# Re-spacing of the weight-unpack pieces through the first group's front stages, and a later residual total in the closing DVE turn

A Trainium2 kernel in raw Bass, reviewed for correctness before it was run.

## The reference

~~~python
import numpy as np
import jax
import jax.numpy as jnp
def _softmax(x, axis=-1):
    return jax.nn.softmax(x, axis=axis)
def _gelu(x):
    return jax.nn.gelu(x, approximate=True)
def _silu(x):
    return jax.nn.silu(x)
def _sigmoid(x):
    return jax.nn.sigmoid(x)
def _layernorm(x, axis=-1, eps=1e-05):
    m = jnp.mean(x, axis=axis, keepdims=True)
    v = jnp.var(x, axis=axis, keepdims=True)
    return (x - m) / jnp.sqrt(v + eps)
def _scatter_add(tgt, idx, src, axis=0):
    return tgt.at[idx].add(src)
def _segment_sum(src, seg, n):
    return jax.ops.segment_sum(src, seg, n)
kernel_name = 'mk_decoder_postln_d1_seqx_r8_f940e2'
def setup_inputs(seed: int=0):
    np.random.seed(seed)
    _w = jnp.asarray
    def _rec_inputs():
        import jax
        import jax.numpy as jnp
        _rk = jax.random.key(seed)
        x = -0.0002928 + 1 * jax.random.normal(jax.random.fold_in(_rk, 1), (16, 128, 256), jnp.float32)
        _lenS = 128 - jax.random.randint(jax.random.fold_in(_rk, 7), (16,), 0, max(1, 128 // 4) + 1, jnp.int32)
        _lenS2 = 128 - jax.random.randint(jax.random.fold_in(_rk, 8), (16,), 0, max(1, 128 // 4) + 1, jnp.int32)
        fside_S2_0 = -0.00337071 + 1.01897 * jax.random.normal(jax.random.fold_in(_rk, 11), (128,), jnp.float32)
        _ctx_2048P = jax.random.normal(jax.random.fold_in(_rk, 12), (16, 16, 256), jnp.float32)
        _ctx_2048c = jax.random.dirichlet(jax.random.fold_in(_rk, 512), 0.3 * jnp.ones((16,), jnp.float32), (16, 128))
        _ctx_2048t = jnp.einsum('bsk,bkd->bsd', _ctx_2048c, _ctx_2048P)
        _ctx_2048t = _ctx_2048t * jax.lax.rsqrt(jnp.mean(jnp.square(_ctx_2048t)) + 1e-12) * 0.953939
        ctx_2048 = 0.000675642 + 1.00031 * (_ctx_2048t + 0.3 * jax.random.normal(jax.random.fold_in(_rk, 612), (16, 128, 256), jnp.float32))
        return (x, fside_S2_0, ctx_2048)
    x, fside_S2_0, ctx_2048 = _rec_inputs()
    def _L0_attn_setup():
        import jax, jax.numpy as jnp
        import numpy as np
        H = 16
        CHUNK = 64
        EPS = 1e-05
        def _forward(x, wq, wk, wv, wo, fq1_w, fq1_b, fq2_w, fq2_b, fk1_w, fk1_b, fk2_w, fk2_b, norm_w):
            B, L, D = x.shape
            dk = D // H
            def proj(w):
                return (x @ w.T).reshape(B, L, H, dk).transpose(0, 2, 1, 3)
            q, k, v = (proj(wq), proj(wk), proj(wv))
            q = (q @ fq1_w.T + fq1_b) * (q @ fq2_w.T + fq2_b)
            k = (k @ fk1_w.T + fk1_b) * (k @ fk2_w.T + fk2_b)
            scale = dk ** (-0.5)
            n = L // CHUNK
            qc = q.reshape(B, H, n, CHUNK, dk) * scale
            kc = k.reshape(B, H, n, CHUNK, dk)
            vc = v.reshape(B, H, n, CHUNK, dk)
            kv = jnp.einsum('bhncd,bhnce->bhnde', kc, vc)
            kv = jnp.cumsum(kv, axis=2)
            kv = jnp.concatenate([jnp.zeros_like(kv[:, :, :1]), kv[:, :, :-1]], axis=2)
            inter = jnp.einsum('bhncd,bhnde->bhnce', qc, kv)
            s = jnp.einsum('bhncd,bhnmd->bhncm', qc, kc)
            mask = jnp.tril(jnp.ones((CHUNK, CHUNK), bool))
            s = jnp.where(mask, s, 0.0)
            intra = jnp.einsum('bhncm,bhnmd->bhncd', s, vc)
            o = (inter + intra).reshape(B, H, L, dk)
            o = o * jax.lax.rsqrt(jnp.mean(o * o, axis=-1, keepdims=True) + EPS) * norm_w
            o = o.transpose(0, 2, 1, 3).reshape(B, L, D)
            return o @ wo.T
        key = jax.random.key(seed)
        ks = jax.random.split(key, 16)
        B, L, D = (2, 512, 256)
        dk = D // H
        g = 2 ** (-2.5)
        def xav(k, n):
            lim = g * np.sqrt(6.0 / (2 * n))
            return jax.random.uniform(k, (n, n), jnp.float32, -lim, lim)
        return {'x': jax.random.normal(ks[0], (B, L, D), jnp.float32), 'wq': xav(ks[1], D), 'wk': xav(ks[2], D), 'wv': xav(ks[3], D), 'wo': xav(ks[4], D), 'fq1_w': xav(ks[5], dk), 'fq1_b': jnp.zeros((dk,), jnp.float32), 'fq2_w': xav(ks[6], dk), 'fq2_b': jnp.zeros((dk,), jnp.float32), 'fk1_w': xav(ks[7], dk), 'fk1_b': jnp.zeros((dk,), jnp.float32), 'fk2_w': xav(ks[8], dk), 'fk2_b': jnp.zeros((dk,), jnp.float32), 'norm_w': jnp.ones((dk,), jnp.float32)}
    _L0_attn_all = _L0_attn_setup()
    _L0_attn_in = {k: v for k, v in _L0_attn_all.items() if k in ('wq', 'wk', 'wv', 'wo', 'fq1_w', 'fq1_b', 'fq2_w', 'fq2_b', 'fk1_w', 'fk1_b', 'fk2_w', 'fk2_b', 'norm_w')}
    del _L0_attn_all
    def _L0_xattn_setup():
        import jax, jax.numpy as jnp
        import numpy as np
        key = jax.random.key(seed)
        ks = jax.random.split(key, 5)
        B, D, L, NH = (2, 128, 256, 8)
        H = D // NH
        return {'v': jax.random.normal(ks[0], (B, D, L), jnp.float32), 'k': jax.random.normal(ks[1], (H, L), jnp.float32) * 0.1, 'bias': jax.random.normal(ks[2], (D,), jnp.float32), 'x1': jax.random.normal(ks[3], (B, D, L), jnp.float32), 'x2': jax.random.normal(ks[4], (B, D, L), jnp.float32), 'num_heads': NH}
    _L0_xattn_all = _L0_xattn_setup()
    _L0_xattn_in = {k: v for k, v in _L0_xattn_all.items() if k in ('k',)}
    del _L0_xattn_all
    def _L0_ffn_setup():
        import jax, jax.numpy as jnp
        import numpy as np
        BLOCK_SIZE = 32
        HIDDEN_SIZE = 256
        MLP_DIM = 2048
        NVFP4_LUT = jnp.array([0.0, 0.5, 1.0, 1.5, 2.0, 3.0, 4.0, 6.0, 0.0, -0.5, -1.0, -1.5, -2.0, -3.0, -4.0, -6.0], dtype=jnp.float32)
        def dequant_nvfp4(W_packed, scales, block=BLOCK_SIZE):
            N = W_packed.shape[0]
            low = W_packed & 15
            high = W_packed >> 4 & 15
            idx = jnp.stack([low, high], axis=-1).reshape(N, -1)
            vals = NVFP4_LUT[idx]
            K = vals.shape[1]
            vals = vals.reshape(N, K // block, block) * scales[:, :, None]
            return vals.reshape(N, K)
        key = jax.random.key(seed)
        ks = jax.random.split(key, 7)
        x = jax.random.normal(ks[0], (4, 32, HIDDEN_SIZE), dtype=jnp.float32)
        gate_W_packed = jax.random.randint(ks[1], (MLP_DIM, HIDDEN_SIZE // 2), 0, 32, dtype=jnp.int32)
        gate_scales = jax.random.uniform(ks[2], (MLP_DIM, HIDDEN_SIZE // BLOCK_SIZE), dtype=jnp.float32) * 0.1 + 0.001
        up_W_packed = jax.random.randint(ks[3], (MLP_DIM, HIDDEN_SIZE // 2), 0, 32, dtype=jnp.int32)
        up_scales = jax.random.uniform(ks[4], (MLP_DIM, HIDDEN_SIZE // BLOCK_SIZE), dtype=jnp.float32) * 0.1 + 0.001
        down_W_packed = jax.random.randint(ks[5], (HIDDEN_SIZE, MLP_DIM // 2), 0, 32, dtype=jnp.int32)
        down_scales = jax.random.uniform(ks[6], (HIDDEN_SIZE, MLP_DIM // BLOCK_SIZE), dtype=jnp.float32) * 0.1 + 0.001
        return {'x': x, 'gate_W_packed': gate_W_packed, 'gate_scales': gate_scales, 'up_W_packed': up_W_packed, 'up_scales': up_scales, 'down_W_packed': down_W_packed, 'down_scales': down_scales}
    _L0_ffn_all = _L0_ffn_setup()
    _L0_ffn_in = {k: v for k, v in _L0_ffn_all.items() if k in ('gate_W_packed', 'gate_scales', 'up_W_packed', 'up_scales', 'down_W_packed', 'down_scales')}
    del _L0_ffn_all
    return {'x': x, 'fside_S2_0': fside_S2_0, 'ctx_2048': ctx_2048, 'L0_attn_wq': _L0_attn_in['wq'], 'L0_attn_wk': _L0_attn_in['wk'], 'L0_attn_wv': _L0_attn_in['wv'], 'L0_attn_wo': _L0_attn_in['wo'], 'L0_attn_fq1_w': _L0_attn_in['fq1_w'], 'L0_attn_fq1_b': _L0_attn_in['fq1_b'], 'L0_attn_fq2_w': _L0_attn_in['fq2_w'], 'L0_attn_fq2_b': _L0_attn_in['fq2_b'], 'L0_attn_fk1_w': _L0_attn_in['fk1_w'], 'L0_attn_fk1_b': _L0_attn_in['fk1_b'], 'L0_attn_fk2_w': _L0_attn_in['fk2_w'], 'L0_attn_fk2_b': _L0_attn_in['fk2_b'], 'L0_attn_norm_w': _L0_attn_in['norm_w'], 'L0_xattn_k': _L0_xattn_in['k'], 'L0_ffn_gate_W_packed': _L0_ffn_in['gate_W_packed'], 'L0_ffn_gate_scales': _L0_ffn_in['gate_scales'], 'L0_ffn_up_W_packed': _L0_ffn_in['up_W_packed'], 'L0_ffn_up_scales': _L0_ffn_in['up_scales'], 'L0_ffn_down_W_packed': _L0_ffn_in['down_W_packed'], 'L0_ffn_down_scales': _L0_ffn_in['down_scales']}
def reference(x, fside_S2_0, ctx_2048, L0_attn_wq, L0_attn_wk, L0_attn_wv, L0_attn_wo, L0_attn_fq1_w, L0_attn_fq1_b, L0_attn_fq2_w, L0_attn_fq2_b, L0_attn_fk1_w, L0_attn_fk1_b, L0_attn_fk2_w, L0_attn_fk2_b, L0_attn_norm_w, L0_xattn_k, L0_ffn_gate_W_packed, L0_ffn_gate_scales, L0_ffn_up_W_packed, L0_ffn_up_scales, L0_ffn_down_W_packed, L0_ffn_down_scales):
    import jax
    import jax.numpy as jnp
    def _L0_attn_ref(x, wq, wk, wv, wo, fq1_w, fq1_b, fq2_w, fq2_b, fk1_w, fk1_b, fk2_w, fk2_b, norm_w):
        import jax, jax.numpy as jnp
        import numpy as np
        H = 16
        CHUNK = 64
        EPS = 1e-05
        def _forward(x, wq, wk, wv, wo, fq1_w, fq1_b, fq2_w, fq2_b, fk1_w, fk1_b, fk2_w, fk2_b, norm_w):
            B, L, D = x.shape
            dk = D // H
            def proj(w):
                return (x @ w.T).reshape(B, L, H, dk).transpose(0, 2, 1, 3)
            q, k, v = (proj(wq), proj(wk), proj(wv))
            q = (q @ fq1_w.T + fq1_b) * (q @ fq2_w.T + fq2_b)
            k = (k @ fk1_w.T + fk1_b) * (k @ fk2_w.T + fk2_b)
            scale = dk ** (-0.5)
            n = L // CHUNK
            qc = q.reshape(B, H, n, CHUNK, dk) * scale
            kc = k.reshape(B, H, n, CHUNK, dk)
            vc = v.reshape(B, H, n, CHUNK, dk)
            kv = jnp.einsum('bhncd,bhnce->bhnde', kc, vc)
            kv = jnp.cumsum(kv, axis=2)
            kv = jnp.concatenate([jnp.zeros_like(kv[:, :, :1]), kv[:, :, :-1]], axis=2)
            inter = jnp.einsum('bhncd,bhnde->bhnce', qc, kv)
            s = jnp.einsum('bhncd,bhnmd->bhncm', qc, kc)
            mask = jnp.tril(jnp.ones((CHUNK, CHUNK), bool))
            s = jnp.where(mask, s, 0.0)
            intra = jnp.einsum('bhncm,bhnmd->bhncd', s, vc)
            o = (inter + intra).reshape(B, H, L, dk)
            o = o * jax.lax.rsqrt(jnp.mean(o * o, axis=-1, keepdims=True) + EPS) * norm_w
            o = o.transpose(0, 2, 1, 3).reshape(B, L, D)
            return o @ wo.T
        return _forward(x, wq, wk, wv, wo, fq1_w, fq1_b, fq2_w, fq2_b, fk1_w, fk1_b, fk2_w, fk2_b, norm_w)
    def _L0_xattn_ref(v, k, bias, x1, x2, num_heads):
        import jax, jax.numpy as jnp
        import numpy as np
        B, D, L = v.shape
        H = D // num_heads
        fft_size = 2 * L
        vr = v.reshape(B, H, num_heads, L)
        x1r = x1.reshape(B, H, num_heads, L)
        x2r = x2.reshape(B, H, num_heads, L)
        kv = vr[:, :, :, None, :] * x2r[:, :, None, :, :]
        k_f = jnp.fft.rfft(k.astype(jnp.float32), n=fft_size)
        y = jnp.fft.irfft(jnp.fft.rfft(kv, n=fft_size) * k_f[None, :, None, None, :], n=fft_size)[..., :L]
        skip = bias.astype(jnp.float32).reshape(H, num_heads)[None, :, :, None, None]
        y = y + kv * skip
        out = jnp.einsum('bhijl,bhil->bhjl', y, x1r)
        return out.reshape(B, D, L)
    def _L0_ffn_ref(x, gate_W_packed, gate_scales, up_W_packed, up_scales, down_W_packed, down_scales):
        import jax, jax.numpy as jnp
        import numpy as np
        BLOCK_SIZE = 32
        HIDDEN_SIZE = 256
        MLP_DIM = 2048
        NVFP4_LUT = jnp.array([0.0, 0.5, 1.0, 1.5, 2.0, 3.0, 4.0, 6.0, 0.0, -0.5, -1.0, -1.5, -2.0, -3.0, -4.0, -6.0], dtype=jnp.float32)
        def dequant_nvfp4(W_packed, scales, block=BLOCK_SIZE):
            N = W_packed.shape[0]
            low = W_packed & 15
            high = W_packed >> 4 & 15
            idx = jnp.stack([low, high], axis=-1).reshape(N, -1)
            vals = NVFP4_LUT[idx]
            K = vals.shape[1]
            vals = vals.reshape(N, K // block, block) * scales[:, :, None]
            return vals.reshape(N, K)
        B, S, H = x.shape
        xt = x.reshape(B * S, H)
        Wg = dequant_nvfp4(gate_W_packed, gate_scales)
        Wu = dequant_nvfp4(up_W_packed, up_scales)
        Wd = dequant_nvfp4(down_W_packed, down_scales)
        gate = jnp.einsum('th,nh->tn', xt, Wg)
        up = jnp.einsum('th,nh->tn', xt, Wu)
        gelu = jnp.tanh(0.7978845608028654 * (gate + 0.044715 * gate ** 3)) * gate * 0.5 + gate * 0.5
        inter = gelu * up
        out = jnp.einsum('tn,hn->th', inter, Wd)
        return out.reshape(B, S, H)
    x = _layernorm(x + _L0_attn_ref(x, L0_attn_wq, L0_attn_wk, L0_attn_wv, L0_attn_wo, L0_attn_fq1_w, L0_attn_fq1_b, L0_attn_fq2_w, L0_attn_fq2_b, L0_attn_fk1_w, L0_attn_fk1_b, L0_attn_fk2_w, L0_attn_fk2_b, L0_attn_norm_w), axis=-1)
    x = _layernorm(x + _L0_xattn_ref(x, L0_xattn_k, fside_S2_0, ctx_2048, ctx_2048, 8), axis=-1)
    x = _layernorm(x + _L0_ffn_ref(x, L0_ffn_gate_W_packed, L0_ffn_gate_scales, L0_ffn_up_W_packed, L0_ffn_up_scales, L0_ffn_down_W_packed, L0_ffn_down_scales), axis=-1)
    return x
_drawn_inputs = setup_inputs
def setup_inputs(seed=0):
    import zlib
    import numpy as np
    out = dict(_drawn_inputs(seed))
    spreads = {'L0_attn_fq1_b': (0.0, 0.646),
     'L0_attn_fq2_b': (0.0, 0.615),
     'L0_attn_fk1_b': (0.0, 0.565),
     'L0_attn_fk2_b': (0.0, 0.736),
     'L0_attn_norm_w': (1.0, 0.6)}
    factors = {'L0_attn_wq': 8.0,
     'L0_attn_wk': 6.078,
     'L0_attn_wv': 4.17,
     'L0_attn_wo': 4.151,
     'L0_attn_fq1_w': 7.123,
     'L0_attn_fq2_w': 8.0,
     'L0_attn_fk1_w': 8.0,
     'L0_attn_fk2_w': 5.656}
    for name, (base, spread) in spreads.items():
        noise = np.random.default_rng([zlib.crc32(name.encode()), seed]).standard_normal(out[name].shape)
        drawn = base * np.exp(spread * noise) if base else spread * noise
        out[name] = jnp.asarray(drawn.astype(out[name].dtype))
    for name, factor in factors.items():
        out[name] = (out[name] * factor).astype(out[name].dtype)
    return out
~~~

## The kernel before

This version passed the check below.

Parts that the change does not touch are left out, as marked.

~~~python
import concourse.bass as bass
from concourse import mybir
from contextlib import ExitStack
F32 = mybir.dt.float32
F32R = mybir.dt.float32r
I32 = mybir.dt.int32
ALU = mybir.AluOpType
ACT = mybir.ActivationFunctionType
AX = mybir.AxisListType
P = 128
B, S, D = 16, 128, 256
H, DK = 16, 16
NB = 4
G = B // NB
T = NB * S
KT = D // P
HT = 8
CH, CI = 16, 8
F = 2048
NT = F // P
QC = 256
NQ = F // QC
LN_EPS = 1e-5
RMS_EPS = 1e-5
STEPS = 10
def count(eng, sem, per_group, g, k):
    value = per_group * g + k
    if isinstance(value, int) and value <= 0:
        return
    eng.wait_ge(sem, value)
def nothing(*_):
    pass
def decoder_layer(nc, x, xT, ctx, ctxT, wq, wk, wvT, woT, fT, bias, skip, toep,
# ... lines 34 to 39 left out
    with ExitStack() as stack:
        def sb(name, shape, dt=F32):
            return stack.enter_context(nc.sbuf_tensor(name, shape, dt))
        def sem(name):
            return stack.enter_context(nc.semaphore(name))
# ... lines 45 to 62 left out
        ctxT_sb = sb("ctxT_sb", [P, KT, T])
        res_sb = ctxT_sb[:].rearrange("p k (b t) -> p (k b t)", b=NB).rearrange("p (b f) -> p b f", f=D)
        gate_q = sb("gate_q", [P, 2, T])
        sc_sb = gate_q[:].rearrange("p n (h c) -> p n h c", c=P)
# ... lines 67 to 79 left out
        mv = sb("mv", [P, 3, NB, 2])
        x2_sb = sb("x2_sb", [P, NB, D])
        qbd = sb("qbd", [P, 4, T])
        kv_sb = qbd[:, 0:2, :]
        z_sb = qbd[:, 2:4, :]
        psum = [stack.enter_context(nc.psum_tensor(f"bank{i}", [P, T], F32)) for i in range(8)]
        fb = psum[0:4]
        gate_ps, up_ps = psum[4], psum[5]
        down_ps = psum[6:8]
        skip_ps = x2T_ps = psum[4:6]
        def sems(*names):
            return [sem(n) for n in names]
        ld_fold, ld_wo, ld_toep, ld_small, ld_xT, ld_x, ld_ctxT, ld_ctx, stored = sems(
            "ld_fold", "ld_wo", "ld_toep", "ld_small", "ld_xT", "ld_x", "ld_ctxT", "ld_ctx", "stored")
        ld_w = sems("ld_w_even", "ld_w_odd")
        fold_mm, proj_mm, v_mm, s_mm, o_mm, ms_mm, rT_mm, wo_mm, x1T_mm = sems(
            "fold_mm", "proj_mm", "v_mm", "s_mm", "o_mm", "ms_mm", "rT_mm", "wo_mm", "x1T_mm")
        y_mm, cT_mm, skip_mm, x2T_mm, gate_mm, up_mm, down_mm = sems(
            "y_mm", "cT_mm", "skip_mm", "x2T_mm", "gate_mm", "up_mm", "down_mm")
        fold_ready, q2_ready, v_ready, sq_ready, wide_ready, rT_ready, x1T_ready = sems(
            "fold_ready", "q2_ready", "v_ready", "sq_ready", "wide_ready", "rT_ready", "x1T_ready")
        x2hi_ready, gelu_ready, ihi_ready, relu_ready, whi_ready = sems(
            "x2hi_ready", "gelu_ready", "ihi_ready", "relu_ready", "whi_ready")
        dve_const, bd_ready, qk_ready, qbd_ready, sm_ready, on_ready, z_ready, conv_ready = sems(
            "dve_const", "bd_ready", "qk_ready", "qbd_ready", "sm_ready", "on_ready", "z_ready", "conv_ready")
        ms_ready, newton_step, rms_ready, half_ready, sk_ready, x2lo_ready, inter_ready, ilo_ready = sems(
            "ms_ready", "newton_step", "rms_ready", "half_ready", "sk_ready", "x2lo_ready", "inter_ready", "ilo_ready")
        code_ready, sign_ready, scale_ready, sum4_ready, wlo_ready = sems(
            "code_ready", "sign_ready", "scale_ready", "sum4_ready", "wlo_ready")
        y_ready, st_ready, mv_ready, ve_ready, ln_ready = (
            sems(*[f"{n}{i}" for i in (1, 2, 3)]) for n in ("y_ready", "st_ready", "mv_ready", "ve_ready", "ln_ready"))
        x1_ready, x2_ready, res_ready = ln_ready
        filled, const_ready, pool_mask, kv_ready, prod_ready, sum6_ready, deq_ready = sems(
            "filled", "const_ready", "pool_mask", "kv_ready", "prod_ready", "sum6_ready", "deq_ready")
        rstd_ready = sems("rstd_ready1", "rstd_ready2", "rstd_ready3")
        raw_w = sb("raw_w", [P, 2, QC], I32)
        raw_s = sb("raw_s", [P, 2, QC])
        code = sb("code", [P, 3, QC], I32)
        sgn_scale = sb("sgn_scale", [P, 3, QC])
        relu4 = sb("relu4", [P, 2, QC])
        relu6 = sb("relu6", [P, 2, QC])
        weight = sb("weight", [P, 2, QC])
        x2T_hi = sb("x2T_hi", [P, 2, T], F32R)
        x2T_lo = sb("x2T_lo", [P, 2, T], F32R)
        inter = sb("inter", [P, T])
        inter_hi = sb("inter_hi", [P, 2, T], F32R)
        inter_lo = sb("inter_lo", [P, 2, T], F32R)
        raw_q = ctxT_sb
        raw_k = x1T_sb
        f_bd = gate_q[:].rearrange("p k (b s) -> p (k b) s", s=P)[:, 0:4, :]
        raw_wq = raw_q[:].rearrange("p k (a n) -> p (k a) n", n=D)[:, 0:KT, :]
        raw_wk = raw_k[:].rearrange("p k (a n) -> p (k a) n", n=D)[:, 0:KT, :]
        def channels(tile, kt, h):
            return tile[:, kt, :].rearrange("p (b c) -> p b c", c=S)[:, :, h * CI:(h + 1) * CI]
        def pairs(tile, i):
            return tile[:, i, :].rearrange("p (k b j i) -> p k b j i", k=KT, b=NB, i=CI)
        units = [(m, c) for c in range(NQ) for m in range(3)]
        NU = 2 * len(units)
        UNITS_AHEAD = 13
        packed = [(gate_p, gate_s), (up_p, up_s), (down_p, down_s)]
        scores = [("score", u) for u in range(17)]
        conv = [("conv", h) for h in range(CH)]
        slots = [[] for _ in range(NT)]
        for n in range(4):
            slots[n] = scores[4 * n:4 * n + 4]
        pause = ("pause", 0)
        slots[4] = [scores[16], ("squares", 0), ("squares", 1)]
        slots[5] = [("sums", 0), ("sums", 1), ("rms", 0)]
        slots[6] = [pause, pause, ("wide", 0)]
        slots[7] = [("factor", 0), pause, pause]
        slots[8] = [("outproj", 0), ("outproj", 1), pause]
        slots[9] = [("norm", 0), pause, ("x1T", 0)]
        slots[10] = [pause, pause, conv[0]]
        for n in range(5):
            slots[11 + n] = conv[3 * n + 1:3 * n + 4]
        def schedule(eng, turn, front, gate, up, down, unpack):
            pieces = iter(range(NU + 3))
            def beside(times=1):
                for _ in range(times):
                    for n in pieces:
                        unpack(n)
                        break
            def run(g, stages):
                for name, k in stages:
                    if name in front:
                        front[name](g, k)
            def slot(prev, g, s, times=(0, 0, 0)):
                each = -(-len(slots[s]) // 3)
                for i, part in enumerate((gate, up, down)):
                    beside(times[i])
                    part(prev, s)
                    if g is not None:
                        run(g, slots[s][i * each:(i + 1) * each])
            beside(2)
            turn(None, None, 0, beside)
            for s in range(NT):
                for stage in slots[s]:
                    if stage[0] not in ("conv", "pause") and (stage[0] != "score" or stage[1] % 4 == 0):
                        beside()
                    run(0, [stage])
            turn(None, 0, 1)
            for s in range(NT):
                slot(0, 1, s, (0, 1, 0) if s < 4 else (1, 1, 1) if s < 11 else (1, 0, 1))
            with eng.Fori(2, G) as g:
                turn(g - 2, g - 1, g)
                for s in range(NT):
                    slot(g - 1, g, s)
            turn(G - 2, G - 1, None)
            for s in range(NT):
                slot(G - 1, None, s)
            turn(G - 1, None, None)
        block = stack.enter_context(nc.Block())
        @block.sync
        def _(sp):
            def load(g):
                tok, seq = (g * T, g * NB) if isinstance(g, int) else (sp.snap(g * T), sp.snap(g * NB))
                count(sp, v_mm, 2, g, 0)
                sp.dma_start(xT_sb[:], xT_v[:, :, bass.ds(tok, T)]).then_inc(ld_xT, 16)
                if isinstance(g, int):
                    sp.wait_ge(*((z_ready, 16 * g) if g else (fold_mm, 4)))
                else:
                    count(sp, stored, 16, g, -16)
                sp.dma_start(ctxT_sb[:], ctxT_v[:, :, bass.ds(tok, T)]).then_inc(ld_ctxT, 16)
                count(sp, x2_ready, NB, g, 0)
                sp.dma_start(x_sb[:], x_v[:, bass.ds(seq, NB), :]).then_inc(ld_x, 16)
                sp.dma_start(ctx_sb[:], ctx_v[:, bass.ds(seq, NB), :]).then_inc(ld_ctx, 16)
            sp.dma_start(f_small[:], fT.rearrange("n p e -> p n e")).then_inc(ld_small, 16)
            sp.dma_start(b_small[:, 0:5], bias).then_inc(ld_small, 16)
            sp.dma_start(skip_sb[:], skip).then_inc(ld_small, 16)
            sp.dma_start(raw_wq, wq.rearrange("(k p) n -> p k n", p=P)).then_inc(ld_fold, 16)
            sp.dma_start(raw_wk, wk.rearrange("(k p) n -> p k n", p=P)).then_inc(ld_fold, 16)
            sp.dma_start(wv_sb[:], wvT.rearrange("(k p) n -> p k n", p=P)).then_inc(ld_wo, 16)
            sp.dma_start(wo_sb[:], woT.rearrange("(k p) n -> p k n", p=P)).then_inc(ld_wo, 16)
            def fetch(u):
                m, c = units[u]
                codes, scales = packed[m]
                sp.dma_start(raw_w[:, u % 2, :], codes[:, c * QC:(c + 1) * QC]).then_inc(ld_w[u % 2], 16)
                src = scales[:, c * QC:(c + 1) * QC].unsqueeze(1).broadcast_to([HT, P // HT, QC])
                sp.dma_start(raw_s[:, u % 2, :], src).then_inc(ld_w[u % 2], 16)
            fetch(0)
            fetch(1)
            load(0)
            sp.dma_start(toep_sb[:], toep.rearrange("h p n -> p h n")).then_inc(ld_toep, 16)
            for u in range(2, len(units)):
                if u == UNITS_AHEAD:
                    load(1)
                sp.wait_ge(scale_ready, 2 * u - 2)
                fetch(u)
            with sp.Fori(2, G) as g:
                load(g)
            sp.wait_ge(stored, 16 * G)
        @block.gpsimd
        def _(pool):
            nc.gpsimd.memset(ident[:], 0.0).then_inc(filled, 1)
            nc.gpsimd.memset(causal[:], 1.0).then_inc(filled, 1)
            nc.gpsimd.memset(head_one[:], 1.0).then_inc(filled, 1)
            nc.gpsimd.memset(skip_mat[:], 1.0).then_inc(filled, 1)
            nc.gpsimd.memset(minus_half[:], -0.5).then_inc(filled, 1)
            nc.gpsimd.memset(v_sb[:], 0.0).then_inc(filled, 1)
            nc.gpsimd.memset(act_bias[:, 0:1], -0.5).then_inc(filled, 1)
            nc.gpsimd.memset(act_bias[:, 1:2], -1.5).then_inc(filled, 1)
            pool.wait_ge(filled, 8)
            masks = ((head_one, HT, DK), (skip_mat, CH, CI))
            for tile, n, w in masks:
                nc.gpsimd.affine_select(out=tile[:], in_=tile[:], compare_op=ALU.is_ge, fill=0.0, base=0,
                                        pattern=[[-w, n], [0, w]], channel_multiplier=1).then_inc(pool_mask, 1)
            pool.wait_ge(pool_mask, 2)
            for tile, n, w in masks:
                nc.gpsimd.affine_select(out=tile[:], in_=tile[:], compare_op=ALU.is_ge, fill=0.0, base=w - 1,
                                        pattern=[[w, n], [0, w]], channel_multiplier=-1).then_inc(const_ready, 1)
            nc.gpsimd.affine_select(out=ident[:], in_=ident[:], compare_op=ALU.not_equal, fill=1.0,
                                    base=0, pattern=[[-1, P]], channel_multiplier=1).then_inc(const_ready, 1)
            nc.gpsimd.affine_select(out=causal[:], in_=causal[:], compare_op=ALU.is_ge, fill=0.0,
                                    base=0, pattern=[[1, P]], channel_multiplier=-1).then_inc(const_ready, 1)
            def unpack(step):
                n = step - 1
                if n < 0 or n >= NU:
                    return
                pool.wait_ge(relu_ready, 2 * n + 2)
                pool.wait_ge(sum4_ready, n + 1)
# ... lines 260 to 268 left out
            def rstd(g, ln):
                count(pool, ve_ready[ln], 2, g, 2)
                nc.gpsimd.tensor_tensor(ve[:, ln, :], ve[:, ln, :], minus_half[:].broadcast_to([P, NB]),
                                        ALU.pow).then_inc(rstd_ready[ln], 1)
            def norm(g, _):
                rstd(g, 0)
            def x1T(g, _):
                products(g, 0)
            def skip_products(g):
# ... lines 278 to 280 left out
                nc.gpsimd.tensor_tensor(prod_sb[:].rearrange("p k t -> p (k t)"),
                                        x_sb[:].rearrange("p b f -> p (b f)"),
                                        ctx_sb[:].rearrange("p b f -> p (b f)"), ALU.mult).then_inc(prod_ready, 1)
            def conv(g, h):
                if h < CH - 1:
                    products(g, h + 1)
                if h == 2:
                    skip_products(g)
            def products(g, h):
# ... lines 290 to 295 left out
                for kt in range(KT):
                    v_i = channels(x1T_sb, kt, h).unsqueeze(2).broadcast_to([P, NB, CI, CI])
                    c_j = channels(ctxT_sb, kt, h).unsqueeze(3).broadcast_to([P, NB, CI, CI])
                    nc.gpsimd.tensor_tensor(pairs(kv_sb, h % 2)[:, kt], v_i, c_j, ALU.mult).then_inc(kv_ready, 1)
            def turn(done, prev, g, beside=lambda: None):
                if prev is not None:
                    rstd(prev, 1)
                if g is not None:
                    for _ in range(4):
                        beside()
                if done is not None:
                    rstd(done, 2)
                    at = done * NB if isinstance(done, int) else pool.snap(done * NB)
                    count(pool, res_ready, NB, done, NB)
                    pool.dma_start(out_v[:, bass.ds(at, NB), :], res_sb).then_inc(stored, 16)
            schedule(pool, turn, {"norm": norm, "x1T": x1T, "conv": conv}, nothing, nothing, nothing, unpack)
        @block.scalar
        def _(act):
# ... lines 314 to 352 left out
            def spread(g, u):
# ... lines 354 to 364 left out
                last.then_inc(qbd_ready, 1)
            def score(g, u):
                if u + 2 < 16:
                    spread(g, u + 2)
# ... lines 369 to 372 left out
            def wide(g, _):
                count(act, ms_mm, 2, g, 2)
                count(act, rms_ready, 1, g, 1)
                nc.scalar.activation(rms_sb[:].rearrange("p k (n e) -> p (k n) e", e=DK),
                                     inv_rms[:].unsqueeze(2).broadcast_to([P, NB * H, DK]), ACT.Copy)\
                    .then_inc(wide_ready, 1)
            def factor(g, _):
                for mt in range(KT):
                    count(act, rT_mm, 2, g, mt + 1)
                    nc.scalar.activation(fac_sb[:, mt, :], fb[mt][:, :], ACT.Copy).then_inc(rT_ready, 1)
            def x1T(g, _):
                for j in range(KT):
                    count(act, x1T_mm, 2, g, j + 1)
                    nc.scalar.activation(x1T_sb[:, j, :], fb[2 + j][:, :], ACT.Copy).then_inc(x1T_ready, 1)
            def turn(done, prev, g, beside=lambda: None):
                if g is not None:
                    for p in range(0, 8, 2):
                        proj(g, p)
# ... lines 391 to 393 left out
                    vproj(g, 0)
                if prev is not None:
                    for w in range(2):
                        count(act, x2T_mm, 2, prev, w + 1)
                        nc.scalar.activation(x2T_hi[:, w, :], x2T_ps[w][:, :], ACT.Copy).then_inc(x2hi_ready, 1)
                if g is not None:
                    vproj(g, 1)
            def gelu(g, n):
                count(act, gate_mm, NT, g, n + 1)
                if n:
                    count(act, ilo_ready, NT, g, n)
                nc.scalar.activation(inter[:], gate_ps[:, :], ACT.Gelu_apprx_tanh).then_inc(gelu_ready, 1)
            def inner_hi(g, n):
                count(act, inter_ready, NT, g, n + 1)
                if n >= 2:
                    count(act, down_mm, NT, g, n - 1)
                nc.scalar.activation(inter_hi[:, n % 2, :], inter[:], ACT.Copy).then_inc(ihi_ready, 1)
            schedule(act, turn, {"score": score, "squares": squares, "wide": wide, "factor": factor, "x1T": x1T},
                     gelu, inner_hi, nothing, unpack)
        @block.vector
        def _(dve):
# ... lines 415 to 452 left out
            def proj(g, p):
# ... lines 454 to 460 left out
                nc.vector.scalar_tensor_tensor((qT_sb if is_q else kT_sb)[:, mt, :], fb[1][:, :],
                                               b_small[:, 0:1] if is_q else b_small[:, 2:3],
                                               gate_q[:, (p // 2) % 2, :], ALU.add, ALU.mult).then_inc(qk_ready, 1)
            def score(g, u):
                if u == 16:
                    return
                count(dve, s_mm, 16, g, u + 1)
                count(dve, o_mm, 16, g, u - 1)
                nc.vector.tensor_tensor(sc_sb[:, u % 2], fb[u % 2][:, :].rearrange("p (h c) -> p h c", c=P),
                                        causal[:].unsqueeze(1).broadcast_to([P, 4, P]), ALU.mult).then_inc(sm_ready, 1)
            def rms(g, _):
                count(dve, ms_mm, 2, g, 2)
                if not isinstance(g, int) or g:
                    count(dve, wide_ready, 1, g, 0)
                nc.vector.tensor_scalar(mean_sq[:], fb[0][:, 0:NB * H], 1.0 / DK, RMS_EPS, ALU.mult, ALU.add)\
                    .then_inc(ms_ready, 1)
                count(dve, ms_ready, 1, g, 1)
                nc.vector.tensor_scalar(newton[:].bitcast(I32), mean_sq[:].bitcast(I32), 1, None,
                                        ALU.logical_shift_right).then_inc(newton_step, 1)
                count(dve, newton_step, STEPS, g, 1)
                nc.vector.tensor_scalar(inv_rms[:].bitcast(I32), newton[:].bitcast(I32), -1, 0x5f3759df,
                                        ALU.mult, ALU.add).then_inc(newton_step, 1)
                for i in range(3):
                    count(dve, newton_step, STEPS, g, 3 * i + 2)
                    nc.vector.tensor_tensor(newton[:], inv_rms[:], inv_rms[:], ALU.mult).then_inc(newton_step, 1)
                    count(dve, newton_step, STEPS, g, 3 * i + 3)
                    nc.vector.scalar_tensor_tensor(newton[:], newton[:], -0.5, mean_sq[:], ALU.mult, ALU.mult)\
                        .then_inc(newton_step, 1)
                    count(dve, newton_step, STEPS, g, 3 * i + 4)
                    nc.vector.scalar_tensor_tensor(inv_rms[:], newton[:], 1.5, inv_rms[:], ALU.add, ALU.mult)\
                        .then_inc(rms_ready if i == 2 else newton_step, 1)
            def factor(g, _):
                count(dve, o_mm, 16, g, 16)
                for mt in range(KT):
                    count(dve, rT_ready, 2, g, mt + 1)
                    nc.vector.tensor_tensor(o_sb[:, mt, :], fb[2 + mt][:, :], fac_sb[:, mt, :], ALU.mult)\
                        .then_inc(on_ready, 1)
            def stats(g, ln, tile, j):
                for b in (2 * j, 2 * j + 1):
                    if b == 2:
                        count(dve, st_ready[ln], NB, g, 2)
                    nc.vector.bn_stats(st[:, ln, b, :], tile[:, b, :]).then_inc(st_ready[ln], 1)
                if j == 0:
                    return
                for b in (0, 1):
                    nc.vector.bn_aggr(mv[:, ln, b, :], st[:, ln, b, :]).then_inc(mv_ready[ln], 1)
                count(dve, st_ready[ln], NB, g, 4)
                count(dve, mv_ready[ln], NB, g, 2)
                nc.vector.tensor_scalar(ve[:, ln, 0:2], mv[:, ln, 0:2, 1], LN_EPS, None, ALU.add).then_inc(ve_ready[ln], 1)
                for b in (2, 3):
                    nc.vector.bn_aggr(mv[:, ln, b, :], st[:, ln, b, :]).then_inc(mv_ready[ln], 1)
            def normalise(g, ln, tile, into):
                count(dve, mv_ready[ln], NB, g, NB)
                nc.vector.tensor_scalar(ve[:, ln, 2:4], mv[:, ln, 2:4, 1], LN_EPS, None, ALU.add).then_inc(ve_ready[ln], 1)
                count(dve, rstd_ready[ln], 1, g, 1)
                for b in range(NB):
                    nc.vector.tensor_scalar(into[:, b, :], tile[:, b, :], mv[:, ln, b, 0:1], ve[:, ln, b:b + 1],
                                            ALU.subtract, ALU.mult).then_inc(ln_ready[ln], 1)
            def outproj(g, j):
                count(dve, wo_mm, 2, g, j + 1)
                count(dve, ld_x, 16, g, 16)
                both = x_sb[:, 2 * j:2 * j + 2].rearrange("p b f -> p (b f)")
                nc.vector.tensor_tensor(both, fb[j][:, :], both, ALU.add).then_inc(y_ready[0], 1)
                count(dve, y_ready[0], 2, g, j + 1)
                stats(g, 0, x_sb, j)
            def norm(g, _):
                normalise(g, 0, x_sb, x_sb)
            def conv(g, h):
                if h:
                    conv_sum(g, h - 1)
            def conv_sum(g, h):
                count(dve, y_mm, 16, g, h + 1)
                count(dve, ld_ctxT, 16, g, 16)
                if h >= 2:
                    count(dve, conv_ready, 16, g, h - 1)
                for lt in range(KT):
                    c_i = channels(ctxT_sb, lt, h).unsqueeze(2).broadcast_to([P, NB, CI, CI])
                    last = nc.vector.tensor_tensor(pairs(z_sb, h % 2)[:, lt],
                                                   fb[h % 2][:, :].rearrange("p (k b j i) -> p k b j i", k=KT, b=NB, i=CI)[:, lt],
                                                   c_i, ALU.mult)
                last.then_inc(z_ready, 1)
                count(dve, z_ready, 16, g, h + 1)
                nc.vector.tensor_reduce(conv_sb[:, :, :, h * CI:(h + 1) * CI], pairs(z_sb, h % 2), AX.X, ALU.add)\
                    .then_inc(conv_ready, 1)
            def x2_half(g, j):
                both = x_sb[:, 2 * j:2 * j + 2].rearrange("p b f -> p (b f)")
                ctx2 = ctx_sb[:, 2 * j:2 * j + 2].rearrange("p b f -> p (b f)")
                count(dve, skip_mm, 2, g, j + 1)
                nc.vector.tensor_tensor(ctx2, skip_ps[j][:, :], ctx2, ALU.mult).then_inc(sk_ready, 1)
                count(dve, cT_mm, 2, g, j + 1)
                nc.vector.tensor_tensor(both, fb[2 + j][:, :], both, ALU.add).then_inc(half_ready, 1)
                count(dve, half_ready, 2, g, j + 1)
                count(dve, sk_ready, 2, g, j + 1)
                nc.vector.tensor_tensor(both, both, ctx2, ALU.add).then_inc(y_ready[1], 1)
                count(dve, y_ready[1], 2, g, j + 1)
                stats(g, 1, x_sb, j)
            def turn(done, prev, g, beside=lambda: None):
                if prev is not None:
                    conv_sum(prev, CH - 1)
                if done is not None:
                    if prev is None:
                        dve.wait_ge(stored, 16 * done)
                    count(dve, down_mm, NT, done, NT)
                    for j in range(2):
                        nc.vector.tensor_tensor(res_sb[:, 2 * j:2 * j + 2].rearrange("p b f -> p (b f)"), down_ps[j][:, :],
                                                x2_sb[:, 2 * j:2 * j + 2].rearrange("p b f -> p (b f)"), ALU.add)\
                            .then_inc(y_ready[2], 1)
                if prev is not None:
                    x2_half(prev, 0)
                if g is not None:
                    proj(g, 1)
                    beside()
                if prev is not None:
                    x2_half(prev, 1)
                if g is not None:
                    proj(g, 3)
                    beside()
                if prev is not None:
                    if done is not None:
                        count(dve, y_ready[2], 2, done, 2)
                    normalise(prev, 1, x_sb, x2_sb)
                if g is not None:
                    proj(g, 5)
                    beside()
                    proj(g, 7)
                    beside()
                if done is not None:
                    count(dve, y_ready[2], 2, done, 2)
                    stats(done, 2, res_sb, 0)
                    stats(done, 2, res_sb, 1)
                if prev is not None:
                    for w in range(2):
                        count(dve, x2hi_ready, 2, prev, w + 1)
                        nc.vector.tensor_tensor(x2T_lo[:, w, :], x2T_ps[w][:, :], x2T_hi[:, w, :].bitcast(F32),
                                                ALU.subtract).then_inc(x2lo_ready, 1)
                if done is not None:
                    normalise(done, 2, res_sb, res_sb)
            def split(g, n):
                count(dve, ihi_ready, NT, g, n + 1)
                if n >= 2:
                    count(dve, down_mm, NT, g, n - 1)
                nc.vector.tensor_tensor(inter_lo[:, n % 2, :], inter[:], inter_hi[:, n % 2, :].bitcast(F32),
                                        ALU.subtract).then_inc(ilo_ready, 1)
            def inner(g, n):
                count(dve, up_mm, NT, g, n + 1)
                count(dve, gelu_ready, NT, g, n + 1)
                nc.vector.tensor_tensor(inter[:], up_ps[:, :], inter[:], ALU.mult).then_inc(inter_ready, 1)
            schedule(dve, turn, {"score": score, "rms": rms, "factor": factor, "outproj": outproj, "norm": norm,
                                 "conv": conv}, nothing, inner, split, unpack)
        @block.tensor
        def _(pe):
            pe.wait_ge(ld_fold, 32)
            pe.wait_ge(dve_const, 7)
            for i in range(4):
                raw = raw_wq if i < 2 else raw_wk
                for kt in range(KT):
                    for mt in range(KT):
                        at = kt * D + mt * P
                        last = nc.tensor.matmul(fb[i][:, at:at + P], raw[:, mt, kt * P:(kt + 1) * P], f_bd[:, i, :],
                                                start=True, stop=True)
                last.then_inc(fold_mm, 1)
            pe.wait_ge(ld_wo, 32)
            def proj(g, p):
                mt, is_k, first = p // 4, p % 4 // 2, p % 2
                if p == 0:
                    count(pe, ld_xT, 16, g, 16)
                    count(pe, z_ready, 16, g, 0)
                    if isinstance(g, int):
                        pe.wait_ge(fold_ready, 4)
                if first:
                    count(pe, qk_ready, 4, g, p // 2)
                else:
                    count(pe, q2_ready, 4, g, p // 2)
                w = fold_w[:, 2 * is_k + (0 if first else 1)]
                for kt in range(KT):
                    last = nc.tensor.matmul(fb[first][:, :], w[:, kt, mt * P:(mt + 1) * P], xT_sb[:, kt, :],
                                            start=kt == 0, stop=kt == KT - 1)
                last.then_inc(proj_mm, 1)
            def vproj(g, j):
                if j == 0:
                    count(pe, half_ready, 2, g, 0)
                for b in (2 * j, 2 * j + 1):
                    for kt in range(KT):
                        last = nc.tensor.matmul(fb[2 + j][:, (b % 2) * D:(b % 2 + 1) * D],
                                                xT_sb[:, kt, b * S:(b + 1) * S], wv_sb[:, kt, :],
                                                start=kt == 0, stop=kt == KT - 1)
                last.then_inc(v_mm, 1)
            def score(g, u):
                if u < 16:
                    mt, hc, b = u // 8, u // 4 % 2, u % 4
                    if u == 0:
                        count(pe, qk_ready, 4, g, 4)
                    count(pe, qbd_ready, 16, g, u + 1)
                    if u >= 2:
                        count(pe, sm_ready, 16, g, u - 1)
# ... lines 656 to 670 left out
            def sums(g, mt):
# ... lines 672 to 677 left out
                last.then_inc(ms_mm, 1)
            def factor(g, _):
                count(pe, wide_ready, 1, g, 1)
                wide = rms_sb[:].rearrange("p k t -> p (k t)")
# ... lines 682 to 694 left out
            def x1T(g, _):
                count(pe, x1_ready, NB, g, NB)
                for j in range(KT):
# ... lines 698 to 700 left out
                    last.then_inc(x1T_mm, 1)
            def conv(g, h):
                if h == 0 and isinstance(g, int):
                    pe.wait_ge(ld_toep, 16)
                count(pe, kv_ready, 32, g, 2 * h + 2)
# ... lines 706 to 725 left out
            def x2T(g):
                count(pe, sk_ready, 2, g, 2)
                count(pe, x2_ready, NB, g, NB)
                for w in range(2):
                    for b in range(NB):
                        last = nc.tensor.transpose(x2T_ps[w][:, b * S:(b + 1) * S], x2_sb[:, b, w::2], ident[:])
                    last.then_inc(x2T_mm, 1)
            def turn(done, prev, g, beside=lambda: None):
                if done is not None:
                    down(done, NT - 1)
                if prev is not None:
                    conv_out(prev)
                if g is not None:
                    for p in range(8):
                        proj(g, p)
                    vproj(g, 0)
                if prev is not None:
                    x2T(prev)
                if g is not None:
                    vproj(g, 1)
            def split_mm(ps, w_hi, w_lo, x_hi, x_lo, start, stop):
# ... lines 747 to 749 left out
            def weights_ready(g, n, m):
                if isinstance(g, int) and g == 0 and n % 2 == 0:
                    pe.wait_ge(wlo_ready, 2 * (3 * (n // 2) + m))
            def down(g, n):
                weights_ready(g, n, 3)
                count(pe, ihi_ready, NT, g, n + 1)
                count(pe, ilo_ready, NT, g, n + 1)
                cols = slice(n // 2 * D, (n // 2 + 1) * D)
                for b in range(NB):
                    toks = slice(b * S, (b + 1) * S)
                    last = split_mm(down_ps[b // 2][:, (b % 2) * D:(b % 2 + 1) * D],
                                    inter_hi[:, n % 2, toks], inter_lo[:, n % 2, toks],
                                    ffn_hi[:, 2, n % 2, cols], ffn_lo[:, 2, n % 2, cols],
                                    n == 0 and b % 2 == 0, n == NT - 1)
                last.then_inc(down_mm, 1)
            def times_x2(g, n, m, ps, free, done):
                if n == 0 and m == 0:
                    count(pe, x2hi_ready, 2, g, 2)
                    count(pe, x2lo_ready, 2, g, 2)
                weights_ready(g, n, m + 1)
                if n:
                    count(pe, free, NT, g, n)
                cols = slice(n * P, (n + 1) * P)
                for w in range(2):
                    last = split_mm(ps[:, :], ffn_hi[:, m, w, cols], ffn_lo[:, m, w, cols],
                                    x2T_hi[:, w, :], x2T_lo[:, w, :], w == 0, w == 1)
                last.then_inc(done, 1)
            def gate(g, n):
                times_x2(g, n, 0, gate_ps, gelu_ready, gate_mm)
            def up(g, n):
                times_x2(g, n, 1, up_ps, inter_ready, up_mm)
            def down_before(g, n):
                if n:
                    down(g, n - 1)
            schedule(pe, turn, {"score": score, "sums": sums, "factor": factor, "outproj": outproj, "x1T": x1T,
                                "conv": conv}, gate, up, down_before, nothing)
def kernel(**inputs):
    import numpy as np
# ... lines 788 to 794 left out
    def by_input(packed):
        t = packed.reshape(NT // 2, P, 2, -1).transpose(3, 0, 2, 1)
        return t.reshape(t.shape[0], -1)
    def down_rows(packed):
        t = packed.T.reshape(NT // 2, -1, D).transpose(1, 0, 2)
        return t.reshape(t.shape[0], -1)
    arrays = {
# ... lines 802 to 809 left out
        "fT": np.stack([np.tile(a[f"attn_{n}_w"].T, (heads, 1)) for n in ("fq1", "fq2", "fk1", "fk2")]),
        "bias": np.stack([np.tile(a[n], heads) for n in ("attn_fq1_b", "attn_fq2_b", "attn_fk1_b", "attn_fk2_b",
# ... lines 812 to 823 left out
    aps = {n: nc.dram_tensor(f"in_{n}", v.shape, mybir.dt.from_np(v.dtype), kind="ExternalInput").ap()
           for n, v in arrays.items()}
    out = nc.dram_tensor("out_0", (B, S, D), F32, kind="ExternalOutput").ap()
# ... lines 827 to 830 left out
~~~

## The change

The first group's front end shares the engines with the FFN weight unpack. The change runs each front stage before the unpack piece beside it, and gives pieces only to odd scores and to `rms`, `factor` and `norm`, so that the critical chain of group 0 waits less behind unpack work. The remaining pieces move into the slots of the next trip. In the last turn with a previous group, the residual sum of the finished group now comes after `x2_half`, so the x2 path starts sooner.

~~~diff
--- before.py
+++ after.py
@@ -173,11 +173,11 @@
             beside(2)
             turn(None, None, 0, beside)
             for s in range(NT):
                 for stage in slots[s]:
-                    if stage[0] not in ("conv", "pause") and (stage[0] != "score" or stage[1] % 4 == 0):
+                    run(0, [stage])
+                    if stage[0] in ("rms", "factor", "norm") or stage[0] == "score" and stage[1] % 2:
                         beside()
-                    run(0, [stage])
             turn(None, 0, 1)
             for s in range(NT):
                 slot(0, 1, s, (0, 1, 0) if s < 4 else (1, 1, 1) if s < 11 else (1, 0, 1))
             with eng.Fori(2, G) as g:
@@ -553,26 +553,30 @@
                 count(dve, sk_ready, 2, g, j + 1)
                 nc.vector.tensor_tensor(both, both, ctx2, ALU.add).then_inc(y_ready[1], 1)
                 count(dve, y_ready[1], 2, g, j + 1)
                 stats(g, 1, x_sb, j)
+            def total(done, prev):
+                if prev is None:
+                    dve.wait_ge(stored, 16 * done)
+                count(dve, down_mm, NT, done, NT)
+                for j in range(2):
+                    nc.vector.tensor_tensor(res_sb[:, 2 * j:2 * j + 2].rearrange("p b f -> p (b f)"), down_ps[j][:, :],
+                                            x2_sb[:, 2 * j:2 * j + 2].rearrange("p b f -> p (b f)"), ALU.add)\
+                        .then_inc(y_ready[2], 1)
             def turn(done, prev, g, beside=lambda: None):
                 if prev is not None:
                     conv_sum(prev, CH - 1)
-                if done is not None:
-                    if prev is None:
-                        dve.wait_ge(stored, 16 * done)
-                    count(dve, down_mm, NT, done, NT)
-                    for j in range(2):
-                        nc.vector.tensor_tensor(res_sb[:, 2 * j:2 * j + 2].rearrange("p b f -> p (b f)"), down_ps[j][:, :],
-                                                x2_sb[:, 2 * j:2 * j + 2].rearrange("p b f -> p (b f)"), ALU.add)\
-                            .then_inc(y_ready[2], 1)
+                if done is not None and g is not None:
+                    total(done, prev)
                 if prev is not None:
                     x2_half(prev, 0)
                 if g is not None:
                     proj(g, 1)
                     beside()
                 if prev is not None:
                     x2_half(prev, 1)
+                if done is not None and g is None:
+                    total(done, prev)
                 if g is not None:
                     proj(g, 3)
                     beside()
                 if prev is not None:
~~~

## The check

The check is the build for the chip, then a run in the instruction-level simulator with its race detector on. The run must end, and the outputs must be finite and agree with the reference within bounds. The ways it can end:

A. it passes
B. a data race: two accesses to the same memory (SBUF, PSUM or DRAM) that nothing orders, a PSUM bank conflict among them
C. a semaphore race: a wait that different increments can meet, or an increment or clear that is not ordered with a wait and can change what the wait sees
D. deadlock or hang: instructions wait on each other for ever, whether the build finds the cycle, the simulator stops, or the run times out
E. NaN or inf turns up in an output or on the way
F. wrong values: finite, but they differ from the reference by more than the check allows
G. a read of memory that was never written or still holds another tile's data, or an access out of bounds
H. the build refuses the kernel: no space, an operand or instruction that the hardware rules do not allow, or a check of the builder such as low-precision accumulation
I. the chip stops the program with an error

## The review, before the run

**Piece counts.** `pieces` has NU + 3 = 51 entries (24 units, two halves each). Before the first `turn(None, 0, 1)`, both versions spend `beside(2)` plus four inside DVE's `turn(None, None, 0, beside)`, which makes 6.
- Old stage loop: scores 0, 4, 8, 12, 16 (5), squares 2, sums 2, rms, wide, factor, outproj 2, norm, x1T. That is 16, for a total of 22.
- New stage loop: odd scores 1 to 15 (8), rms, factor, norm. That is 11, for a total of 17.

The slots of the next trip add 4 + 21 + 10 = 35, so 52 calls cover the 51 pieces. No weight half is dropped.

**Weights against PE.** `weights_ready` needs 6k+2, 6k+4 and 6k+6 halves for gate, up and down. Assume a pipeline lag of three pieces. The tightest place is `up` at s = 14, which needs 46 halves, or 49 pieces. The new count there is 17 + 4 + 21 + 7 = 49, just enough. The last `down` needs 51 pieces, and all 51 are issued by slot 15. This side holds.

**SP queue against the unpack (least trusted).** SP issues fetches in order and places the second group's load among them:
`if u == UNITS_AHEAD: load(1)` and then `sp.wait_ge(scale_ready, 2 * u - 2)`.
`UNITS_AHEAD = 13` is not changed. To reach `load(1)`, SP must first pass the wait for u = 12, which is `scale_ready >= 22`.

The name sits in DVE's semaphore group. The reuse wait for the two `raw_w` slots implies one increment per half: unit u-2 ends at count 2u-2. Scaling half n cannot precede piece n, so 22 increments need 22 pieces. The old version supplied exactly 22 before `turn(None, 0, 1)`. That also fits the passing run, which requires scaling to happen in its own piece.

The new version supplies 17. SP passes u = 9 (needs 16) and stops at u = 10 (needs 18), three iterations short of `load(1)`.

`turn(None, 0, 1)` passes no `beside`, so its default does nothing and no piece runs inside it. The engines then stand as follows:
- PE finishes `conv_out(0)` and enters `proj(1, 0)`, where `count(pe, ld_xT, 16, g, 16)` waits for 32. Only `load(0)` has run, so `ld_xT` is 16.
- DVE does `conv_sum(0, 15)` and `x2_half(0, 0)`, then waits in `proj(1, 1)` for projections that PE has not made. Its next piece lies after this turn.
- ACT waits for the same projections in its `proj(1, 0)`.
- Pool waits in `rstd(0, 1)` for `ve_ready[1]`, which DVE produces after its blocked projection.
- SP waits for `scale_ready` from DVE.

The cycle is SP → DVE → PE → SP. It is closed by constant counts, so timing cannot open it. `load(1)` would have had to move to u = 10 at the latest.

**Moved `total`.** It reads `down_ps` (banks 6 and 7) and `x2_sb`, and writes `res_sb`, which aliases `ctxT_sb`.
- In `turn(G-2, G-1, None)` it still follows `conv_sum`, the last DVE reader of `ctxT_sb`.
- It still precedes `normalise(prev, 1, x_sb, x2_sb)`, which waits on `y_ready[2]` before overwriting `x2_sb`.
- `x2_half` uses banks 4 and 5 and `fb[2:4]`, so there is no overlap with banks 6 and 7.
- PE issues `down(done, NT - 1)` before `conv_out`, so the later wait adds no cycle.
- The final turn keeps the `stored` wait of 48.

**Other points.** Running a stage before its piece changes the order on ACT, DVE and Pool. All engines but SP share one schedule, and the group 0 stages do not consume weights. Operands, shapes, dtypes and arithmetic are unchanged, so no numeric risk is added. The omitted unpack bodies are an unseen part. To escape the cycle they would have to scale five halves ahead of their pieces.

Chances: A 3%, B 1%, C 1%, D 93%, E 0.5%, F 0.5%, G 0.5%, H 0.3%, I 0.2%.

Forecast: D

## The result

The version deadlocked.

~~~text
DeadlockException: Deadlock detected!
simulate(): machine quiescent with 6 timeline(s) still parked — deadlock:
  core 0 I-1071: parked on SemWait { wait: SyncWait { sync_type: semaphore, id: 112, ant_name: Some("proj_mm"), wait_mode: sem_ge_imm, wait_value: Some(9), wait_reg: None }, receive_overhead_ns: 4 }
  core 0 I-2371: parked on SemWait { wait: SyncWait { sync_type: semaphore, id: 112, ant_name: Some("proj_mm"), wait_mode: sem_ge_imm, wait_value: Some(10), wait_reg: None }, receive_overhead_ns: 11 }
  core 0 I-373: parked on SemWait { wait: SyncWait { sync_type: semaphore, id: 170, ant_name: Some("ve_ready2"), wait_mode: sem_ge_imm, wait_value: Some(2), wait_reg: None }, receive_overhead_ns: 35 }
  core 0 I-375: parked on DeviceAcquire { device: Engine { engine: Pool, component: WAIT_STAGE }, role: OTHER, parts: DeviceParts { mask: 65535, mode: 0 } }
  core 0 I-4127: parked on SemWait { wait: SyncWait { sync_type: semaphore, id: 104, ant_name: Some("ld_xT"), wait_mode: sem_ge_imm, wait_value: Some(32), wait_reg: None }, receive_overhead_ns: 12 }
  core 0 I-94: parked on SemWait { wait: SyncWait { sync_type: semaphore, id: 157, ant_name: Some("scale_ready"), wait_mode: sem_ge_imm, wait_value: Some(18), wait_reg: None }, receive_overhead_ns: 0 }
  Core 0: DVE waits for PE, PE waits for SP, SP waits for DVE.
  The program has branches, so an instruction said to be still to come may never run.
  Core 0: DVE is stuck at I-2371 (EventSemaphore, just before kernel.py:461): proj_mm (Sem112) is 8 and must be >= 10. PE I-4130 (Matmult, kernel.py:640) would add 1, but comes 3 instructions after I-4127, where PE is stuck; 15 more instructions would add to it.
  Core 0: PE is stuck at I-4127 (EventSemaphore, just before kernel.py:640): ld_xT (Sem104) is 16 and must be >= 32. SP I-103 (DMACopy, kernel.py:197) would add 16, but comes 6 instructions after I-94, where SP is stuck; 1 more instruction would add to it.
  Core 0: SP is stuck at I-94 (DMACopy, kernel.py:216): scale_ready (Sem157) is 17 and must be >= 18. DVE I-2430 (TensorScalarPtr, kernel.py:451) would add 1, but comes 37 instructions after I-2371, where DVE is stuck; 30 more instructions would add to it.
  Core 0: PL is stuck at I-373 (TensorTensor, kernel.py:271): ve_ready2 (Sem170) is 0 and must be >= 2. DVE I-2388 (TensorScalarPtr, kernel.py:509) would add 1, but comes 12 instructions after I-2371, where DVE is stuck; 5 more instructions would add to it.
[cut]
~~~

## The repair

A later version passed the same check. Against the failing version:

~~~diff
--- before.py
+++ after.py
@@ -129,59 +129,63 @@
         f_bd = gate_q[:].rearrange("p k (b s) -> p (k b) s", s=P)[:, 0:4, :]
         raw_wq = raw_q[:].rearrange("p k (a n) -> p (k a) n", n=D)[:, 0:KT, :]
         raw_wk = raw_k[:].rearrange("p k (a n) -> p (k a) n", n=D)[:, 0:KT, :]
         def channels(tile, kt, h):
             return tile[:, kt, :].rearrange("p (b c) -> p b c", c=S)[:, :, h * CI:(h + 1) * CI]
         def pairs(tile, i):
             return tile[:, i, :].rearrange("p (k b j i) -> p k b j i", k=KT, b=NB, i=CI)
         units = [(m, c) for c in range(NQ) for m in range(3)]
         NU = 2 * len(units)
-        UNITS_AHEAD = 13
         packed = [(gate_p, gate_s), (up_p, up_s), (down_p, down_s)]
         scores = [("score", u) for u in range(17)]
         conv = [("conv", h) for h in range(CH)]
         slots = [[] for _ in range(NT)]
         for n in range(4):
             slots[n] = scores[4 * n:4 * n + 4]
         pause = ("pause", 0)
         slots[4] = [scores[16], ("squares", 0), ("squares", 1)]
         slots[5] = [("sums", 0), ("sums", 1), ("rms", 0)]
         slots[6] = [pause, pause, ("wide", 0)]
         slots[7] = [("factor", 0), pause, pause]
         slots[8] = [("outproj", 0), ("outproj", 1), pause]
         slots[9] = [("norm", 0), pause, ("x1T", 0)]
         slots[10] = [pause, pause, conv[0]]
         for n in range(5):
             slots[11 + n] = conv[3 * n + 1:3 * n + 4]
+        def with_piece(name, k):
+            return name in ("rms", "factor", "norm") or name == "score" and k % 2 == 1
+        START = 2
+        FIRST = START + 4 + sum(with_piece(*stage) for slot in slots for stage in slot)
+        UNITS_FIRST = FIRST // 2 + 2
         def schedule(eng, turn, front, gate, up, down, unpack):
             pieces = iter(range(NU + 3))
             def beside(times=1):
                 for _ in range(times):
                     for n in pieces:
                         unpack(n)
                         break
             def run(g, stages):
                 for name, k in stages:
                     if name in front:
                         front[name](g, k)
             def slot(prev, g, s, times=(0, 0, 0)):
                 each = -(-len(slots[s]) // 3)
                 for i, part in enumerate((gate, up, down)):
                     beside(times[i])
                     part(prev, s)
                     if g is not None:
                         run(g, slots[s][i * each:(i + 1) * each])
-            beside(2)
+            beside(START)
             turn(None, None, 0, beside)
             for s in range(NT):
                 for stage in slots[s]:
                     run(0, [stage])
-                    if stage[0] in ("rms", "factor", "norm") or stage[0] == "score" and stage[1] % 2:
+                    if with_piece(*stage):
                         beside()
             turn(None, 0, 1)
             for s in range(NT):
                 slot(0, 1, s, (0, 1, 0) if s < 4 else (1, 1, 1) if s < 11 else (1, 0, 1))
             with eng.Fori(2, G) as g:
                 turn(g - 2, g - 1, g)
                 for s in range(NT):
                     slot(g - 1, g, s)
             turn(G - 2, G - 1, None)
@@ -215,19 +219,19 @@
                 codes, scales = packed[m]
                 sp.dma_start(raw_w[:, u % 2, :], codes[:, c * QC:(c + 1) * QC]).then_inc(ld_w[u % 2], 16)
                 src = scales[:, c * QC:(c + 1) * QC].unsqueeze(1).broadcast_to([HT, P // HT, QC])
                 sp.dma_start(raw_s[:, u % 2, :], src).then_inc(ld_w[u % 2], 16)
             fetch(0)
             fetch(1)
             load(0)
             sp.dma_start(toep_sb[:], toep.rearrange("h p n -> p h n")).then_inc(ld_toep, 16)
             for u in range(2, len(units)):
-                if u == UNITS_AHEAD:
+                if u == UNITS_FIRST:
                     load(1)
                 sp.wait_ge(scale_ready, 2 * u - 2)
                 fetch(u)
             with sp.Fori(2, G) as g:
                 load(g)
             sp.wait_ge(stored, 16 * G)
         @block.gpsimd
         def _(pool):
             nc.gpsimd.memset(ident[:], 0.0).then_inc(filled, 1)
~~~

## Which parts matter

Each of these was run through the same check:

- only the part of the repair at lines 155 to 155 (from `def schedule(eng, turn, front, gate, up, down, unpack):`) of the failing version: deadlocked, as before
- the repair without its part at lines 138 to 138 (from `UNITS_AHEAD = 13`) of the failing version: passed the check
- the repair without its part at lines 173 to 173 (from `beside(2)`) of the failing version: passed the check
- the repair without its part at lines 178 to 178 (from `if stage[0] in ("rms", "factor", "norm") or stage[0] == "score" and st`) of the failing version: passed the check

## Why

**The fault.** Two places must agree and no longer do. The new condition in `schedule`, `if stage[0] in ("rms", "factor", "norm") or stage[0] == "score" and stage[1] % 2:`, sets how many unpack pieces run before `turn(None, 0, 1)`. The unchanged constant `UNITS_AHEAD = 13` sets where SP issues `load(1)` among the weight fetches.

**The arithmetic.** On DVE, `beside(2)` and the four `beside()` calls in `turn(None, None, 0, beside)` give 6 pieces.
- The old stage loop added 16: five scores, two `squares`, two `sums`, `rms`, `wide`, `factor`, two `outproj`, `norm` and `x1T`. The total was 22.
- The new loop adds 11: eight odd scores, `rms`, `factor` and `norm`. The total is 17.

The tool's "scale_ready (Sem157) is 17" matches one increment per piece. Its "30 more instructions would add to it", besides I-2430, leaves 31, and 17 + 31 is the 48 of `NU`.

SP waits with `sp.wait_ge(scale_ready, 2 * u - 2)` before each `fetch(u)` from u = 2 on. At u = 9 it needs 16 and passes. At u = 10 it needs 18 and stops. To reach `load(1)` at u = 13 it must pass u = 12, which needs 22: exactly the old total.

**The cycle, in code order.**
- SP stands at I-94, the first DMA of `fetch(10)`. Three fetches of two DMAs each put the first DMA of `load(1)` six instructions later, as the tool says of I-103.
- PE is in `proj(1, 0)`, at `count(pe, ld_xT, 16, g, 16)`, which needs 32. Only `load(0)` has run, so the value is 16. I-103 would add the rest.
- DVE is in `proj(1, 1)`, where `proj_mm` is 8 and must be 10. PE's matmul I-4130 lies three instructions behind PE's wait. DVE's next scaling, I-2430, lies 37 instructions behind DVE's wait, because `turn(None, 0, 1)` passes no `beside`.

So SP waits for DVE, DVE for PE and PE for SP. The instruction parked on `proj_mm` 9 fits ACT's own group 1 projections. Pool's wait for 2 on `ve_ready2` is for one increment from `stats` in `x2_half(0, 1)` and one from `normalise` of group 0, both of which follow `proj(1, 1)` on DVE. Both are victims outside the cycle.

**The repair.** The definitions before `schedule` compute `FIRST` = 2 + 4 + 11 = 17 and `UNITS_FIRST` = 17 // 2 + 2 = 10. The SP loop then tests `if u == UNITS_FIRST:`, so `load(1)` comes before the wait for 18 and after the wait for 16. For the old count of 22 the same formula gives 13.

The definitions alone still deadlocked, since nothing used them. Leaving `UNITS_AHEAD` in place, leaving the literal `beside(2)`, or leaving the written-out condition each passed, so those three parts are tidying. The cure is the definitions together with the SP test. It removes the cycle and does not merely quiet the checker. The literal `UNITS_AHEAD = 10` should do the same (not run).

The repair leaves the move of `total` and the new order of `run` before `beside()` as they were, so neither causes the deadlock.

**Not settled.** The SP test was not tried alone; it needs the definitions. By the same counting, placing `load(1)` much earlier should also hang: its wait on `z_ready` would hold back fetches that group 0's pieces still need (not run).

## On a chip

The same hang is to be expected on a chip: the waits and increments are fixed counts in each engine's program, so no timing can open the cycle. This rests on the code, and on the Trainium skill's page "Debugging Trainium Hangs", which names an unsatisfiable set of semaphore waits as a cause of kernel hangs; no chip run is shown.

## The review in hindsight

The review was right, and in detail. The deciding step was to count pieces on both sides of the edit (22 before, 17 after) and to hold that number against a constant in another engine's program: "SP passes u = 9 (needs 16) and stops at u = 10 (needs 18), three iterations short of `load(1)`." The tool shows the same 17 and 18.

It inferred one `scale_ready` increment per piece from the slot-reuse wait and the passing run; the message confirms it. It then placed PE, DVE, ACT and Pool at the very waits that the tool lists, by following each engine's code order inside `turn(None, 0, 1)`. The u = 10 in its remark that `load(1)` had to move to u = 10 at the latest equals the value of `UNITS_FIRST`. It also cleared the moved `total`, which the repair left in place. No real flaw shows.

## What to carry to other kernels

When work pieces are redistributed over a schedule, recount how many run before each point where the engines wait for one another, and compare the count with every constant in other queues that was set from it. A load placed in one in-order queue behind waits on a consumer's progress can close a cycle if that consumer now makes less progress before it needs the load. Compute such a position from the schedule, as `UNITS_FIRST` does, so that the two are less likely to drift apart; the literal 4 in `FIRST` must still match the `beside()` calls inside the first `turn`. A total that still adds up at the end does not show that enough was done at the midpoint.
